# Early-split schedule, parity double-buffering of the first z tiles, and respread MLP interleave in the DLRM tower kernel

A Trainium2 kernel in raw Bass, reviewed for correctness before it was run.

## The reference

~~~python
import numpy as np
import jax
import jax.numpy as jnp
def _softmax(x, axis=-1):
    return jax.nn.softmax(x, axis=axis)
def _gelu(x):
    return jax.nn.gelu(x, approximate=True)
def _silu(x):
    return jax.nn.silu(x)
def _sigmoid(x):
    return jax.nn.sigmoid(x)
def _layernorm(x, axis=-1, eps=1e-05):
    m = jnp.mean(x, axis=axis, keepdims=True)
    v = jnp.var(x, axis=axis, keepdims=True)
    return (x - m) / jnp.sqrt(v + eps)
def _scatter_add(tgt, idx, src, axis=0):
    return tgt.at[idx].add(src)
def _segment_sum(src, seg, n):
    return jax.ops.segment_sum(src, seg, n)
kernel_name = 'mk_dlrm_tower_d1_rec_r8_cf8154'
def setup_inputs(seed: int=0):
    np.random.seed(seed)
    _w = jnp.asarray
    def _rec_inputs():
        import jax
        import jax.numpy as jnp
        _tk = jax.random.key(seed)
        dense_ctx = jax.random.normal(jax.random.fold_in(_tk, 190), (2048, 16), jnp.float32)
        ids = jnp.stack([jax.random.randint(jax.random.fold_in(_tk, 200 + f), (2048,), 0, v, jnp.int32) for f, v in enumerate([1250, 1250, 125000, 125000, 125000, 1250, 1000, 125000, 12500, 12500, 1000, 1250, 125000, 1250, 12500, 1250, 12500, 12500, 1000, 1000, 1250, 1000, 125000, 12500, 12500, 1250, 1250, 1000, 1250, 12500, 1000, 1250, 12500, 1000, 1250, 12500, 1000, 12500, 1250, 1250])], axis=1)
        tbl_0 = 0.05 * jax.random.normal(jax.random.fold_in(_tk, 500 + 0), (1250, 32), jnp.float32)
        tbl_1 = 0.05 * jax.random.normal(jax.random.fold_in(_tk, 500 + 1), (1250, 32), jnp.float32)
        tbl_2 = 0.05 * jax.random.normal(jax.random.fold_in(_tk, 500 + 2), (125000, 32), jnp.float32)
        tbl_3 = 0.05 * jax.random.normal(jax.random.fold_in(_tk, 500 + 3), (125000, 32), jnp.float32)
        tbl_4 = 0.05 * jax.random.normal(jax.random.fold_in(_tk, 500 + 4), (125000, 32), jnp.float32)
        tbl_5 = 0.05 * jax.random.normal(jax.random.fold_in(_tk, 500 + 5), (1250, 32), jnp.float32)
        tbl_6 = 0.05 * jax.random.normal(jax.random.fold_in(_tk, 500 + 6), (1000, 32), jnp.float32)
        tbl_7 = 0.05 * jax.random.normal(jax.random.fold_in(_tk, 500 + 7), (125000, 32), jnp.float32)
        tbl_8 = 0.05 * jax.random.normal(jax.random.fold_in(_tk, 500 + 8), (12500, 32), jnp.float32)
        tbl_9 = 0.05 * jax.random.normal(jax.random.fold_in(_tk, 500 + 9), (12500, 32), jnp.float32)
        tbl_10 = 0.05 * jax.random.normal(jax.random.fold_in(_tk, 500 + 10), (1000, 32), jnp.float32)
        tbl_11 = 0.05 * jax.random.normal(jax.random.fold_in(_tk, 500 + 11), (1250, 32), jnp.float32)
        tbl_12 = 0.05 * jax.random.normal(jax.random.fold_in(_tk, 500 + 12), (125000, 32), jnp.float32)
        tbl_13 = 0.05 * jax.random.normal(jax.random.fold_in(_tk, 500 + 13), (1250, 32), jnp.float32)
        tbl_14 = 0.05 * jax.random.normal(jax.random.fold_in(_tk, 500 + 14), (12500, 32), jnp.float32)
        tbl_15 = 0.05 * jax.random.normal(jax.random.fold_in(_tk, 500 + 15), (1250, 32), jnp.float32)
        tbl_16 = 0.05 * jax.random.normal(jax.random.fold_in(_tk, 500 + 16), (12500, 32), jnp.float32)
        tbl_17 = 0.05 * jax.random.normal(jax.random.fold_in(_tk, 500 + 17), (12500, 32), jnp.float32)
        tbl_18 = 0.05 * jax.random.normal(jax.random.fold_in(_tk, 500 + 18), (1000, 32), jnp.float32)
        tbl_19 = 0.05 * jax.random.normal(jax.random.fold_in(_tk, 500 + 19), (1000, 32), jnp.float32)
        tbl_20 = 0.05 * jax.random.normal(jax.random.fold_in(_tk, 500 + 20), (1250, 32), jnp.float32)
        tbl_21 = 0.05 * jax.random.normal(jax.random.fold_in(_tk, 500 + 21), (1000, 32), jnp.float32)
        tbl_22 = 0.05 * jax.random.normal(jax.random.fold_in(_tk, 500 + 22), (125000, 32), jnp.float32)
        tbl_23 = 0.05 * jax.random.normal(jax.random.fold_in(_tk, 500 + 23), (12500, 32), jnp.float32)
        tbl_24 = 0.05 * jax.random.normal(jax.random.fold_in(_tk, 500 + 24), (12500, 32), jnp.float32)
        tbl_25 = 0.05 * jax.random.normal(jax.random.fold_in(_tk, 500 + 25), (1250, 32), jnp.float32)
        tbl_26 = 0.05 * jax.random.normal(jax.random.fold_in(_tk, 500 + 26), (1250, 32), jnp.float32)
        tbl_27 = 0.05 * jax.random.normal(jax.random.fold_in(_tk, 500 + 27), (1000, 32), jnp.float32)
        tbl_28 = 0.05 * jax.random.normal(jax.random.fold_in(_tk, 500 + 28), (1250, 32), jnp.float32)
        tbl_29 = 0.05 * jax.random.normal(jax.random.fold_in(_tk, 500 + 29), (12500, 32), jnp.float32)
        tbl_30 = 0.05 * jax.random.normal(jax.random.fold_in(_tk, 500 + 30), (1000, 32), jnp.float32)
        tbl_31 = 0.05 * jax.random.normal(jax.random.fold_in(_tk, 500 + 31), (1250, 32), jnp.float32)
        tbl_32 = 0.05 * jax.random.normal(jax.random.fold_in(_tk, 500 + 32), (12500, 32), jnp.float32)
        tbl_33 = 0.05 * jax.random.normal(jax.random.fold_in(_tk, 500 + 33), (1000, 32), jnp.float32)
        tbl_34 = 0.05 * jax.random.normal(jax.random.fold_in(_tk, 500 + 34), (1250, 32), jnp.float32)
        tbl_35 = 0.05 * jax.random.normal(jax.random.fold_in(_tk, 500 + 35), (12500, 32), jnp.float32)
        tbl_36 = 0.05 * jax.random.normal(jax.random.fold_in(_tk, 500 + 36), (1000, 32), jnp.float32)
        tbl_37 = 0.05 * jax.random.normal(jax.random.fold_in(_tk, 500 + 37), (12500, 32), jnp.float32)
        tbl_38 = 0.05 * jax.random.normal(jax.random.fold_in(_tk, 500 + 38), (1250, 32), jnp.float32)
        tbl_39 = 0.05 * jax.random.normal(jax.random.fold_in(_tk, 500 + 39), (1250, 32), jnp.float32)
        _rk = jax.random.fold_in(_tk, 7)
        W_top1 = 0.0354441 * jax.random.normal(jax.random.fold_in(_tk, 801), (796, 512), jnp.float32)
        W_top2 = 0.0441942 * jax.random.normal(jax.random.fold_in(_tk, 802), (512, 256), jnp.float32)
        W_top3 = 0.0625 * jax.random.normal(jax.random.fold_in(_tk, 803), (256, 1), jnp.float32)
        b_top1 = jnp.zeros((512,), jnp.float32)
        b_top2 = jnp.zeros((256,), jnp.float32)
        return (dense_ctx, ids, tbl_0, tbl_1, tbl_2, tbl_3, tbl_4, tbl_5, tbl_6, tbl_7, tbl_8, tbl_9, tbl_10, tbl_11, tbl_12, tbl_13, tbl_14, tbl_15, tbl_16, tbl_17, tbl_18, tbl_19, tbl_20, tbl_21, tbl_22, tbl_23, tbl_24, tbl_25, tbl_26, tbl_27, tbl_28, tbl_29, tbl_30, tbl_31, tbl_32, tbl_33, tbl_34, tbl_35, tbl_36, tbl_37, tbl_38, tbl_39, W_top1, b_top1, W_top2, b_top2, W_top3)
    dense_ctx, ids, tbl_0, tbl_1, tbl_2, tbl_3, tbl_4, tbl_5, tbl_6, tbl_7, tbl_8, tbl_9, tbl_10, tbl_11, tbl_12, tbl_13, tbl_14, tbl_15, tbl_16, tbl_17, tbl_18, tbl_19, tbl_20, tbl_21, tbl_22, tbl_23, tbl_24, tbl_25, tbl_26, tbl_27, tbl_28, tbl_29, tbl_30, tbl_31, tbl_32, tbl_33, tbl_34, tbl_35, tbl_36, tbl_37, tbl_38, tbl_39, W_top1, b_top1, W_top2, b_top2, W_top3 = _rec_inputs()
    def _L0_rec_setup():
        import jax, jax.numpy as jnp
        import numpy as np
        NUM_FIELDS = 40
        EMBED_DIM = 32
        BATCH = 512
        NUM_PAIRS = NUM_FIELDS * (NUM_FIELDS - 1) // 2
        key = jax.random.key(seed)
        k1, k2 = jax.random.split(key)
        inputs = jax.random.normal(k1, (BATCH, NUM_FIELDS, EMBED_DIM), dtype=jnp.float32)
        std = (2.0 / (EMBED_DIM + EMBED_DIM)) ** 0.5
        bilinear_matrices = jax.random.normal(k2, (NUM_PAIRS, EMBED_DIM, EMBED_DIM), dtype=jnp.float32) * std
        return {'inputs': inputs, 'bilinear_matrices': bilinear_matrices}
    _L0_rec_all = _L0_rec_setup()
    _L0_rec_in = {k: v for k, v in _L0_rec_all.items() if k in ('bilinear_matrices',)}
    del _L0_rec_all
    return {'dense_ctx': dense_ctx, 'ids': ids, 'tbl_0': tbl_0, 'tbl_1': tbl_1, 'tbl_2': tbl_2, 'tbl_3': tbl_3, 'tbl_4': tbl_4, 'tbl_5': tbl_5, 'tbl_6': tbl_6, 'tbl_7': tbl_7, 'tbl_8': tbl_8, 'tbl_9': tbl_9, 'tbl_10': tbl_10, 'tbl_11': tbl_11, 'tbl_12': tbl_12, 'tbl_13': tbl_13, 'tbl_14': tbl_14, 'tbl_15': tbl_15, 'tbl_16': tbl_16, 'tbl_17': tbl_17, 'tbl_18': tbl_18, 'tbl_19': tbl_19, 'tbl_20': tbl_20, 'tbl_21': tbl_21, 'tbl_22': tbl_22, 'tbl_23': tbl_23, 'tbl_24': tbl_24, 'tbl_25': tbl_25, 'tbl_26': tbl_26, 'tbl_27': tbl_27, 'tbl_28': tbl_28, 'tbl_29': tbl_29, 'tbl_30': tbl_30, 'tbl_31': tbl_31, 'tbl_32': tbl_32, 'tbl_33': tbl_33, 'tbl_34': tbl_34, 'tbl_35': tbl_35, 'tbl_36': tbl_36, 'tbl_37': tbl_37, 'tbl_38': tbl_38, 'tbl_39': tbl_39, 'W_top1': W_top1, 'b_top1': b_top1, 'W_top2': W_top2, 'b_top2': b_top2, 'W_top3': W_top3, 'L0_rec_bilinear_matrices': _L0_rec_in['bilinear_matrices']}
def reference(dense_ctx, ids, tbl_0, tbl_1, tbl_2, tbl_3, tbl_4, tbl_5, tbl_6, tbl_7, tbl_8, tbl_9, tbl_10, tbl_11, tbl_12, tbl_13, tbl_14, tbl_15, tbl_16, tbl_17, tbl_18, tbl_19, tbl_20, tbl_21, tbl_22, tbl_23, tbl_24, tbl_25, tbl_26, tbl_27, tbl_28, tbl_29, tbl_30, tbl_31, tbl_32, tbl_33, tbl_34, tbl_35, tbl_36, tbl_37, tbl_38, tbl_39, W_top1, b_top1, W_top2, b_top2, W_top3, L0_rec_bilinear_matrices):
    import jax
    import jax.numpy as jnp
    def _L0_rec_ref(inputs, bilinear_matrices):
        import jax, jax.numpy as jnp
        import numpy as np
        NUM_FIELDS = 40
        EMBED_DIM = 32
        BATCH = 512
        NUM_PAIRS = NUM_FIELDS * (NUM_FIELDS - 1) // 2
        num_fields = inputs.shape[1]
        iidx, jidx = jnp.triu_indices(num_fields, k=1)
        xi = inputs[:, iidx, :]
        xj = inputs[:, jidx, :]
        out = jnp.einsum('bpd,pde,bpe->bp', xi, bilinear_matrices, xj)
        return out
    e = jnp.stack([tbl_0[ids[:, 0]], tbl_1[ids[:, 1]], tbl_2[ids[:, 2]], tbl_3[ids[:, 3]], tbl_4[ids[:, 4]], tbl_5[ids[:, 5]], tbl_6[ids[:, 6]], tbl_7[ids[:, 7]], tbl_8[ids[:, 8]], tbl_9[ids[:, 9]], tbl_10[ids[:, 10]], tbl_11[ids[:, 11]], tbl_12[ids[:, 12]], tbl_13[ids[:, 13]], tbl_14[ids[:, 14]], tbl_15[ids[:, 15]], tbl_16[ids[:, 16]], tbl_17[ids[:, 17]], tbl_18[ids[:, 18]], tbl_19[ids[:, 19]], tbl_20[ids[:, 20]], tbl_21[ids[:, 21]], tbl_22[ids[:, 22]], tbl_23[ids[:, 23]], tbl_24[ids[:, 24]], tbl_25[ids[:, 25]], tbl_26[ids[:, 26]], tbl_27[ids[:, 27]], tbl_28[ids[:, 28]], tbl_29[ids[:, 29]], tbl_30[ids[:, 30]], tbl_31[ids[:, 31]], tbl_32[ids[:, 32]], tbl_33[ids[:, 33]], tbl_34[ids[:, 34]], tbl_35[ids[:, 35]], tbl_36[ids[:, 36]], tbl_37[ids[:, 37]], tbl_38[ids[:, 38]], tbl_39[ids[:, 39]]], axis=1)
    z = _L0_rec_ref(e, L0_rec_bilinear_matrices)
    z = z.reshape(z.shape[0], -1)
    h = jnp.concatenate([z, dense_ctx], axis=1)
    h = jnp.maximum(h @ W_top1 + b_top1, 0.0)
    h = jnp.maximum(h @ W_top2 + b_top2, 0.0)
    y = h @ W_top3
    return y
_drawn_inputs = setup_inputs
def setup_inputs(seed=0):
    import zlib
    import numpy as np
    out = dict(_drawn_inputs(seed))
    spreads = {'b_top1': (0.0, 0.1), 'b_top2': (0.0, 0.1)}
    factors = {'tbl_0': 3.523,
     'tbl_1': 3.296,
     'tbl_2': 3.39,
     'tbl_3': 2.961,
     'tbl_4': 3.248,
     'tbl_5': 3.002,
     'tbl_6': 3.388,
     'tbl_7': 3.264,
     'tbl_8': 3.118,
     'tbl_9': 2.999,
     'tbl_10': 3.266,
     'tbl_11': 3.539,
     'tbl_12': 3.04,
     'tbl_13': 3.287,
     'tbl_14': 3.173,
     'tbl_15': 3.406,
     'tbl_16': 3.178,
     'tbl_17': 3.125,
     'tbl_18': 3.519,
     'tbl_19': 3.349,
     'tbl_20': 3.12,
     'tbl_21': 3.326,
     'tbl_22': 3.273,
     'tbl_23': 3.024,
     'tbl_24': 3.395,
     'tbl_25': 3.437,
     'tbl_26': 3.175,
     'tbl_27': 3.374,
     'tbl_28': 3.236,
     'tbl_29': 3.235,
     'tbl_30': 3.187,
     'tbl_31': 2.984,
     'tbl_32': 3.305,
     'tbl_33': 3.318,
     'tbl_34': 3.321,
     'tbl_35': 3.104,
     'tbl_36': 3.52,
     'tbl_37': 3.415,
     'tbl_38': 3.388,
     'tbl_39': 3.098}
    for name, (base, spread) in spreads.items():
        noise = np.random.default_rng([zlib.crc32(name.encode()), seed]).standard_normal(out[name].shape)
        drawn = base * np.exp(spread * noise) if base else spread * noise
        out[name] = jnp.asarray(drawn.astype(out[name].dtype))
    for name, factor in factors.items():
        out[name] = (out[name] * factor).astype(out[name].dtype)
    return out
~~~

## The kernel before

This version passed the check below.

~~~python
from contextlib import ExitStack
import numpy as np
import concourse.bass as bass
from concourse import mybir
P = 128
BATCH = 2048
FIELDS = 40
EMB = 32
DENSE = 16
HID1 = 512
HID2 = 256
CHUNK = 256
BT = CHUNK // P
CHUNKS = BATCH // CHUNK
PER = P // EMB
BLOCKS = FIELDS // PER
BCOLS = BT * P
GROUPS = [(I, J) for J in range(BLOCKS) for I in range(J + 1)]
NG = len(GROUPS)
FIRST = [J * (J + 1) // 2 for J in range(BLOCKS)]
def members(g):
    I, J = GROUPS[g]
    return range(PER if I < J else PER - 1)
PAIRS = [(PER * I + a, PER * J + s) for g, (I, J) in enumerate(GROUPS) for a in members(g) for s in range(PER)
         if PER * I + a < PER * J + s]
PLACE = {pair: n for n, pair in enumerate(PAIRS)}
WCOLS = (1 + len(PAIRS)) * EMB
PIECE = 30
PIECES = len(PAIRS) // PIECE
RAW = PIECE * EMB
RAW_RING = 4
ZK = 8
ZT = (NG + ZK - 1) // ZK
H1T = HID1 // P
H2T = HID2 // P
E_RING = 5
USES = BLOCKS // E_RING
ROWS_PER_BLOCK = PER * BT
FULL = 16
LEAD = 2
PROD_RING = 3
ALU = mybir.AluOpType
ACT = mybir.ActivationFunctionType
F32 = mybir.dt.float32
F32R = mybir.dt.float32r
I32 = mybir.dt.int32
assert len(PAIRS) == PIECE * PIECES and NG % ZK == ZK - 1 and DENSE == 4 * PER and CHUNKS % 2 == 0
def tile_end(g, a):
    I, J = GROUPS[g]
    return (PLACE[PER * I + a, PER * J + PER - 1] + 2) * EMB
def pieces_of_tile(g, a):
    return (tile_end(g, a) - EMB - 1) // RAW + 1
SPLIT_FIRST = 8
SPLIT_AFTER = [0] * NG
SPLIT_AFTER[0] = SPLIT_AFTER[2] = 3
for g in range(3, NG):
    SPLIT_AFTER[g] = min(1, PIECES - SPLIT_FIRST - sum(SPLIT_AFTER))
SPLIT_BY = [SPLIT_FIRST + sum(SPLIT_AFTER[:g]) for g in range(NG)]
assert all(SPLIT_BY[g] >= pieces_of_tile(g, members(g)[-1]) for g in range(NG))
assert SPLIT_BY[-1] + SPLIT_AFTER[-1] == PIECES
def spread_step(J, half):
    return FIRST[J] + min(1 + half, J)
def turn_step(J):
    return max(FIRST[J] - LEAD, spread_step(J - 1, 1)) if J else 0
def tails_group(J):
    return max(FIRST[J] - 1, 0)
MLP_ITEMS = H1T + H2T + 1
MLP_DEPTH = [ZT] * H1T + [H1T] * H2T + [H2T]
MLP_UNITS = [(n, k) for n in range(MLP_ITEMS) for k in range(MLP_DEPTH[n])]
KEEP_FIRST = 2 * ZK
MLP_AT = {("turn", 0): 4, ("spread", 0, 0): 2, ("spread", 0, 1): 1, ("turn", 1): 3, ("spread", 1, 0): 2,
          ("spread", 1, 1): 2, ("turn", 2): 2, ("spread", 2, 1): 1, ("spread", 3, 1): 1}
for step in range(2, NG):
    if step < KEEP_FIRST and step not in (5, 8) or step > KEEP_FIRST and step % 2:
        MLP_AT["step", step] = min(1, (ZT * H1T if step < KEEP_FIRST else len(MLP_UNITS)) - sum(MLP_AT.values()))
def points():
    for step in range(NG):
        for J in range(BLOCKS):
            if turn_step(J) == step:
                yield "turn", J
            for half in range(2):
                if spread_step(J, half) == step:
                    yield "spread", J, half
        yield "step", step
MLP_PART = {}
given = 0
for point in points():
    MLP_PART[point] = MLP_UNITS[given:given + MLP_AT.get(point, 0)]
    given += MLP_AT.get(point, 0)
assert given == len(MLP_UNITS)
assert all(n >= H1T for step in range(KEEP_FIRST, NG) for n, k in MLP_PART["step", step])
def build_tower(nc, t_ids, tables, t_m, t_w1, t_w2, t_cols, t_dense, t_ident, t_pick, t_spread, t_out):
    with ExitStack() as ctx:
        def sb(name, shape, dt=F32):
            return ctx.enter_context(nc.sbuf_tensor(name, shape, dt))
        def sem(name):
            return ctx.enter_context(nc.semaphore(name))
        W = sb("W", [P, WCOLS], F32R)
        S = sb("S", [P, FIELDS - 1, CHUNK], F32R)
        X = sb("X", [P, BLOCKS, CHUNK])
        E = sb("E", [P, E_RING, BT, PER * EMB])
        HL = sb("HL", [P, 2, 2, CHUNK], F32R)
        prod = sb("prod", [P, PROD_RING, PER, CHUNK])
        z = sb("z", [P, ZT, CHUNK])
        stage = sb("stage", [P, ZT * HID1 + H1T * HID2])
        cols = sb("cols", [P, H1T + 2 * H2T])
        dense = sb("dense", [P, CHUNK])
        idx = [sb(f"idx{p}", [P, BT * FIELDS], I32) for p in range(2)]
        ident = sb("ident", [P, P])
        pick = sb("pick", [P, 2 * EMB - PER])
        spread = sb("spread", [P, PER, P], F32R)
        h1 = sb("h1", [P, H1T, CHUNK])
        h2 = sb("h2", [P, H2T, CHUNK])
        y = sb("y", [1, CHUNK])
        b1, b2, w3 = cols[:, 0:H1T], cols[:, H1T:H1T + H2T], cols[:, H1T + H2T:]
        w1 = stage[:, 0:ZT * HID1].rearrange("p (t h) -> p t h", t=ZT)
        w2 = stage[:, ZT * HID1:].rearrange("p (t h) -> p t h", t=H1T)
        raw = [stage[:, s * RAW:(s + 1) * RAW] for s in range(RAW_RING)]
        assert RAW_RING * RAW <= ZT * HID1 + H1T * HID2
        spread_raw = prod[:, 0, :, 0:P]
        t_ps = ctx.enter_context(nc.psum_tensor("t_ps", [P, 2, PER, CHUNK], F32))
        turn_ps = ctx.enter_context(nc.psum_tensor("turn_ps", [P, 2 * CHUNK], F32))
        z_ps = ctx.enter_context(nc.psum_tensor("z_ps", [P, 2, 2 * CHUNK], F32))
        mlp_ps = ctx.enter_context(nc.psum_tensor("mlp_ps", [P, 2 * CHUNK], F32))
        consts_in = sem("consts_in")
        mlp_in = sem("mlp_in")
        raw_in = [sem(f"raw_in{s}") for s in range(RAW_RING)]
        idx_in = [sem(f"idx_in{p}") for p in range(2)]
        dense_in = sem("dense_in")
        gathered = [sem(f"gathered{s}") for s in range(E_RING)]
        slot_taken = sem("slot_taken")
        y_out = sem("y_out")
        y_free = sem("y_free")
        spread_ready = sem("spread_ready")
        heads_split = sem("heads_split")
        weights_split = sem("weights_split")
        turned = sem("turned")
        spread_done = sem("spread_done")
        turn_free = sem("turn_free")
        tails = sem("tails")
        t_ready = sem("t_ready")
        mul_done = sem("mul_done")
        summed = sem("summed")
        z_kept = sem("z_kept")
        z_last = sem("z_last")
        mlp_ready = sem("mlp_ready")
        mlp_kept = sem("mlp_kept")
        block = ctx.enter_context(nc.Block())
        @block.sync
        def _(sp):
            def load_ids(c, par):
                sp.dma_start(idx[par][:, :], t_ids[c]).then_inc(idx_in[par], FULL)
            def load_piece(n):
                s = n % RAW_RING
                if n >= RAW_RING:
                    sp.wait_ge(weights_split, n - RAW_RING + 1)
                sp.dma_start(raw[s], t_m[:, n * RAW:(n + 1) * RAW]).then_inc(raw_in[s], FULL)
            def load_dense(c):
                sp.dma_start(dense[:, :], t_dense[c]).then_inc(dense_in, FULL)
            def store_y(c):
                sp.wait_ge(mlp_kept, (c + 1) * MLP_ITEMS)
                sp.dma_start(t_out[c], y[:, :]).then_inc(y_out, FULL)
                sp.wait_ge(y_out, (c + 1) * FULL)
                sp.sem_inc(y_free, 1)
            load_ids(0, 0)
            sp.sem_inc(y_free, 1)
            sp.dma_start(ident[:, :], t_ident).then_inc(consts_in, FULL)
            sp.dma_start(spread_raw, t_spread).then_inc(consts_in, FULL)
            for n in range(RAW_RING):
                load_piece(n)
            load_ids(1, 1)
            sp.dma_start(pick[:, :], t_pick).then_inc(consts_in, FULL)
            sp.dma_start(cols[:, :], t_cols).then_inc(consts_in, FULL)
            load_dense(0)
            for n in range(RAW_RING, PIECES):
                load_piece(n)
            sp.wait_ge(weights_split, PIECES)
            sp.dma_start(w1, t_w1.rearrange("(t p) h -> p t h", p=P)).then_inc(mlp_in, FULL)
            sp.dma_start(w2, t_w2.rearrange("(t p) h -> p t h", p=P)).then_inc(mlp_in, FULL)
            with sp.Fori(0, CHUNKS // 2 - 1) as pair:
                for par in range(2):
                    c = 2 * pair + par
                    sp.wait_ge(turned, (c + 1) * BLOCKS)
                    load_ids(c + 2, par)
                    sp.wait_ge(z_last, c + 1)
                    load_dense(c + 1)
                    store_y(c)
            sp.wait_ge(z_last, CHUNKS - 1)
            load_dense(CHUNKS - 1)
            store_y(CHUNKS - 2)
            store_y(CHUNKS - 1)
            sp.wait_ge(y_out, CHUNKS * FULL)
        @block.gpsimd
        def _(pool):
            def gather_chunk(c, par, first):
                for J in range(BLOCKS):
                    if not first or J >= E_RING:
                        pool.wait_ge(turned, c * BLOCKS + J - E_RING + 1)
                        pool.sem_inc(slot_taken, 1)
                    for bt in range(BT):
                        for s in range(PER):
                            f = J * PER + s
                            pool.indirect_dma_start(
                                out=E[:, J % E_RING, bt, s * EMB:(s + 1) * EMB], out_offset=None,
                                in_=tables[f],
                                in_offset=bass.IndirectOffsetOnAxis(
                                    ap=idx[par][:, bt * FIELDS + f:bt * FIELDS + f + 1], axis=0),
                            ).then_inc(gathered[J % E_RING], FULL)
            for par in range(2):
                pool.wait_ge(idx_in[par], FULL)
                gather_chunk(par, par, par == 0)
            with pool.Fori(1, CHUNKS // 2) as pair:
                for par in range(2):
                    pool.wait_ge(idx_in[par], (pair + 1) * FULL)
                    pool.sem_inc(slot_taken, 1)
                    gather_chunk(2 * pair + par, par, False)
        @block.tensor
        def _(pe):
            def turn(c, J, first):
                pe.wait_ge(gathered[J % E_RING], (c * USES + J // E_RING + 1) * ROWS_PER_BLOCK * FULL)
                if not first or J > 0:
                    pe.wait_ge(turn_free, c * 3 * BLOCKS + 3 * J)
                for bt in range(BT):
                    last = pe.transpose(turn_ps[:, bt * P:(bt + 1) * P], E[:, J % E_RING, bt, :], ident[:, :])
                last.then_inc(turned, 1)
            def spread_half(c, J, half):
                if half == 0:
                    pe.wait_ge(tails, c * BLOCKS + J + 1)
                pe.wait_ge(turn_free, c * 3 * BLOCKS + 3 * J + 1 + half)
                for n in range(2):
                    last = pe.matmul(turn_ps[:, n * CHUNK:(n + 1) * CHUNK], spread[:, 2 * half + n, :],
                                     HL[:, J % 2, half, :], start=True, stop=True)
                last.then_inc(spread_done, 1)
            def transform(c, g, first):
                I, J = GROUPS[g]
                if g >= 2:
                    pe.wait_ge(mul_done, c * NG + g - 1)
                if I == J:
                    pe.wait_ge(turn_free, c * 3 * BLOCKS + 3 * J + 3)
                if first:
                    pe.wait_ge(weights_split, pieces_of_tile(g, members(g)[-1]))
                for a in members(g):
                    end = tile_end(g, a)
                    last = pe.matmul(t_ps[:, g % 2, a, :], W[:, end - P:end], S[:, PER * I + a, :],
                                     start=True, stop=True)
                last.then_inc(t_ready, 1)
            def sum_pairs(c, g):
                T, k = g // ZK, g % ZK
                pe.wait_ge(mul_done, c * NG + g + 1)
                if k == 0 and T >= 2:
                    pe.wait_ge(z_kept, c * (ZT - 1) + T - 1)
                for a in members(g):
                    peers = [h for h in range(T * ZK, min((T + 1) * ZK, NG)) if a in members(h)]
                    last = pe.matmul(z_ps[a * EMB:(a + 1) * EMB, T % 2, 0:CHUNK],
                                     pick[:, EMB - PER - PER * k:2 * EMB - PER - PER * k],
                                     prod[:, g % PROD_RING, a, :], start=(g == peers[0]), stop=(g == peers[-1]))
                last.then_inc(summed, 1)
            def mlp_matmul(done, n, k):
                if n == 0 and k == 0:
                    pe.wait_ge(mlp_in, 2 * FULL)
                    pe.wait_ge(z_kept, done * (ZT - 1))
                if n == 0 and k == ZT - 1:
                    pe.wait_ge(z_last, done)
                if n > 0 and k == 0:
                    pe.wait_ge(mlp_kept, (done - 1) * MLP_ITEMS + n)
                if n < H1T:
                    out, weights, x = mlp_ps[:, 0:CHUNK], w1[:, k, n * P:(n + 1) * P], z[:, k, :]
                elif n < H1T + H2T:
                    m = n - H1T
                    out, weights, x = mlp_ps[:, 0:CHUNK], w2[:, k, m * P:(m + 1) * P], h1[:, k, :]
                else:
                    out, weights, x = mlp_ps[0:1, 0:CHUNK], w3[:, k:k + 1], h2[:, k, :]
                last = pe.matmul(out, weights, x, start=(k == 0), stop=(k == MLP_DEPTH[n] - 1))
                if k == MLP_DEPTH[n] - 1:
                    last.then_inc(mlp_ready, 1)
            def mlp_after(c, first, *point):
                if not first:
                    for n, k in MLP_PART[point]:
                        mlp_matmul(c, n, k)
            def chunk(c, first):
                for step in range(NG + 2):
                    for J in range(BLOCKS):
                        if turn_step(J) == step:
                            turn(c, J, first)
                            mlp_after(c, first, "turn", J)
                        for half in range(2):
                            if spread_step(J, half) == step:
                                spread_half(c, J, half)
                                mlp_after(c, first, "spread", J, half)
                    if step < NG:
                        transform(c, step, first)
                    if step >= 2:
                        sum_pairs(c, step - 2)
                    if step < NG:
                        mlp_after(c, first, "step", step)
            pe.wait_ge(consts_in, 4 * FULL)
            pe.wait_ge(spread_ready, 1)
            chunk(0, True)
            with pe.Fori(1, CHUNKS) as c:
                chunk(c, False)
            for n, k in MLP_UNITS:
                mlp_matmul(CHUNKS, n, k)
        @block.scalar
        def _(act):
            def split_heads(n):
                s = n % RAW_RING
                act.wait_ge(raw_in[s], (n // RAW_RING + 1) * FULL)
                nc.scalar.activation(W[:, EMB + n * RAW:EMB + (n + 1) * RAW], raw[s], ACT.Copy).then_inc(heads_split, 1)
            def keep_turned(c, J):
                src = turn_ps[:, 0:CHUNK]
                act.wait_ge(turned, c * BLOCKS + J + 1)
                nc.scalar.activation(X[:, J, :], src, ACT.Copy)
                nc.scalar.activation(HL[0:P // 2, J % 2, 0, :], src[0:P // 2, :], ACT.Copy)
                nc.scalar.activation(HL[P // 2:P, J % 2, 1, :], src[P // 2:P, :], ACT.Copy).then_inc(turn_free, 1)
            def keep_spread(c, J, half):
                f = J * PER + 2 * half
                kept = min(f + 2, FIELDS - 1) - f
                act.wait_ge(spread_done, c * 2 * BLOCKS + 2 * J + half + 1)
                nc.scalar.activation(S[:, f:f + kept, :], turn_ps[:, 0:kept * CHUNK].rearrange(
                    "p (f b) -> p f b", f=kept), ACT.Copy).then_inc(turn_free, 1)
            def keep_z(c, T):
                act.wait_ge(summed, c * NG + (T + 1) * ZK)
                nc.scalar.activation(z[:, T, :], z_ps[:, T % 2, 0:CHUNK], ACT.Copy).then_inc(z_kept, 1)
            def keep_mlp(done, n):
                act.wait_ge(mlp_ready, (done - 1) * MLP_ITEMS + n + 1)
                if n < H1T:
                    out = nc.scalar.activation(h1[:, n, :], mlp_ps[:, 0:CHUNK], ACT.Relu, bias=b1[:, n:n + 1])
                elif n < H1T + H2T:
                    m = n - H1T
                    out = nc.scalar.activation(h2[:, m, :], mlp_ps[:, 0:CHUNK], ACT.Relu, bias=b2[:, m:m + 1])
                else:
                    act.wait_ge(y_free, done)
                    out = nc.scalar.activation(y[:, :], mlp_ps[0:1, 0:CHUNK], ACT.Copy)
                out.then_inc(mlp_kept, 1)
            def keep_mlp_after(c, first, *point):
                if not first:
                    for n, k in MLP_PART[point]:
                        if k == MLP_DEPTH[n] - 1:
                            keep_mlp(c, n)
            def chunk(c, first):
                for step in range(NG + 2):
                    for J in range(BLOCKS):
                        if turn_step(J) == step:
                            keep_turned(c, J)
                            keep_mlp_after(c, first, "turn", J)
                        for half in range(2):
                            if spread_step(J, half) == step:
                                keep_spread(c, J, half)
                                keep_mlp_after(c, first, "spread", J, half)
                    if step >= 2 and (step - 2) % ZK == ZK - 1 and step - 2 >= ZK:
                        keep_z(c, (step - 2) // ZK)
                    if step == KEEP_FIRST:
                        keep_z(c, 0)
                    if step < NG:
                        keep_mlp_after(c, first, "step", step)
                        if first:
                            for n in range(SPLIT_BY[step], SPLIT_BY[step] + SPLIT_AFTER[step]):
                                split_heads(n)
            act.wait_ge(consts_in, 4 * FULL)
            nc.scalar.activation(spread[:, :, :], spread_raw, ACT.Copy).then_inc(spread_ready, 1)
            for n in range(SPLIT_FIRST):
                split_heads(n)
            chunk(0, True)
            with act.Fori(1, CHUNKS) as c:
                chunk(c, False)
            for n in range(MLP_ITEMS):
                keep_mlp(CHUNKS, n)
        @block.vector
        def _(dve):
            def split_tails(n):
                part = slice(EMB + n * RAW, EMB + (n + 1) * RAW)
                dve.wait_ge(heads_split, n + 1)
                nc.vector.tensor_tensor(W[P // 2:P, part], raw[n % RAW_RING][P // 2:P, :], W[P // 2:P, part].bitcast(F32),
                                        ALU.subtract).then_inc(weights_split, 1)
            def take_tails(c, J):
                dve.wait_ge(turn_free, c * 3 * BLOCKS + 3 * J + 1)
                low, high = slice(0, P // 2), slice(P // 2, P)
                nc.vector.tensor_tensor(HL[high, J % 2, 0, :], X[low, J, :], HL[low, J % 2, 0, :].bitcast(F32),
                                        ALU.subtract)
                nc.vector.tensor_tensor(HL[low, J % 2, 1, :], X[high, J, :], HL[high, J % 2, 1, :].bitcast(F32),
                                        ALU.subtract).then_inc(tails, 1)
            def multiply(c, g):
                J, n = GROUPS[g][1], len(members(g))
                dve.wait_ge(t_ready, c * NG + g + 1)
                if g >= PROD_RING:
                    dve.wait_ge(summed, c * NG + g - PROD_RING + 1)
                nc.vector.tensor_tensor(prod[:, g % PROD_RING, 0:n, :], t_ps[:, g % 2, 0:n, :],
                                        X[:, J, :].unsqueeze(1).broadcast_to([P, n, CHUNK]),
                                        ALU.mult).then_inc(mul_done, 1)
            def chunk(c, first):
                for g in range(NG):
                    for J in range(BLOCKS):
                        if tails_group(J) == g:
                            take_tails(c, J)
                    multiply(c, g)
                    if first:
                        for n in range(SPLIT_BY[g], SPLIT_BY[g] + SPLIT_AFTER[g]):
                            split_tails(n)
                dve.wait_ge(summed, (c + 1) * NG)
                dve.wait_ge(dense_in, (c + 1) * FULL)
                nc.vector.tensor_tensor(z[:, ZT - 1, :], z_ps[:, (ZT - 1) % 2, 0:CHUNK], dense[:, :],
                                        ALU.add).then_inc(z_last, 1)
            nc.vector.memset(W[:, 0:EMB].bitcast(F32), 0.0)
            for n in range(SPLIT_FIRST):
                split_tails(n)
            chunk(0, True)
            with dve.Fori(1, CHUNKS) as c:
                chunk(c, False)
def pair_index(i, j):
    return i * FIELDS - i * (i + 1) // 2 + j - i - 1
def laid_out(inputs):
    ids = np.asarray(inputs["ids"]).reshape(CHUNKS, BT, P, FIELDS).transpose(0, 2, 1, 3)
    arrays = {"ids": np.ascontiguousarray(ids.reshape(CHUNKS, P, BT * FIELDS))}
    for f in range(FIELDS):
        arrays[f"tbl_{f}"] = np.ascontiguousarray(inputs[f"tbl_{f}"])
    M = np.asarray(inputs["L0_rec_bilinear_matrices"])
    W1 = np.asarray(inputs["W_top1"])
    pairs = FIELDS * (FIELDS - 1) // 2
    m = np.stack([M[pair_index(i, j)] for i, j in PAIRS], axis=1)
    w1 = np.zeros((ZT * P, HID1), W1.dtype)
    for g, (I, J) in enumerate(GROUPS):
        for a in members(g):
            for s in range(PER):
                if PER * I + a < PER * J + s:
                    w1[g // ZK * P + EMB * a + PER * (g % ZK) + s] = W1[pair_index(PER * I + a, PER * J + s)]
    x = np.asarray(inputs["dense_ctx"])
    dense = np.zeros((CHUNKS, P, CHUNK), x.dtype)
    for r in range(DENSE):
        row = EMB * (r // PER) + PER * (NG % ZK) + r % PER
        w1[(ZT - 1) * P + row] = W1[pairs + r]
        dense[:, row, :] = x[:, r].reshape(CHUNKS, CHUNK)
    arrays["m"] = np.concatenate([m.reshape(EMB, len(PAIRS) * EMB)] * PER)
    arrays["w1"] = w1
    arrays["dense"] = dense
    arrays["w2"] = np.ascontiguousarray(inputs["W_top2"])
    arrays["cols"] = np.concatenate([np.asarray(inputs[key]).reshape(-1, P) for key in ("b_top1", "b_top2", "W_top3")]).T.copy()
    arrays["ident"] = np.eye(P, dtype=np.float32)
    pick = np.zeros((P, 2 * EMB - PER), np.float32)
    spread = np.zeros((P, PER, P), np.float32)
    for r in range(P):
        pick[r, EMB - PER + r // EMB] = 1
        quadrant, row = divmod(r, EMB)
        for s in range(PER):
            if quadrant % 2 == s % 2:
                head = (quadrant < 2) == (s < 2)
                for q in (0, 2) if head else (1, 3):
                    spread[r, s, q * EMB + row] = 1
    arrays["pick"] = pick
    arrays["spread"] = spread
    return arrays
def kernel(**inputs):
    import concourse.bacc as bacc
    from concourse.bass_utils import run_bass_kernel_spmd
    nc = bacc.Bacc("TRN2", target_bir_lowering=False, num_devices=1)
    arrays = laid_out(inputs)
    ap = {name: nc.dram_tensor(f"in_{name}", a.shape, mybir.dt.from_np(a.dtype), kind="ExternalInput").ap()
          for name, a in arrays.items()}
    out = nc.dram_tensor("out_y", (CHUNKS, 1, CHUNK), F32, kind="ExternalOutput").ap()
    build_tower(nc, ap["ids"], [ap[f"tbl_{f}"] for f in range(FIELDS)], ap["m"], ap["w1"], ap["w2"],
                ap["cols"], ap["dense"], ap["ident"], ap["pick"], ap["spread"], out)
    result = run_bass_kernel_spmd(nc, [{f"in_{name}": a for name, a in arrays.items()}], core_ids=[0])
    return np.asarray(result.results[0]["out_y"]).reshape(BATCH, 1)
~~~

## The change

The change removes the pressure on the tower's first layer to finish early in each chunk. Three of the seven z tiles get a second copy chosen by chunk parity, so `keep_z` can evacuate each PSUM tile as soon as it is summed while the previous chunk's MLP matmuls spread over more steps. The chunk loop is unrolled by two so that parity is static, and a wait on `mlp_kept` closes each chunk. The start-up is also rebalanced: constants load first and fewer weight pieces are split before the first group.

~~~diff
--- before.py
+++ after.py
@@ -49,13 +49,14 @@
     I, J = GROUPS[g]
     return (PLACE[PER * I + a, PER * J + PER - 1] + 2) * EMB
 def pieces_of_tile(g, a):
     return (tile_end(g, a) - EMB - 1) // RAW + 1
-SPLIT_FIRST = 8
+SPLIT_FIRST = 4
 SPLIT_AFTER = [0] * NG
-SPLIT_AFTER[0] = SPLIT_AFTER[2] = 3
-for g in range(3, NG):
-    SPLIT_AFTER[g] = min(1, PIECES - SPLIT_FIRST - sum(SPLIT_AFTER))
+for g, pieces in ((0, 3), (2, 4), (3, 1), (4, 1), (5, 3), (9, 2)):
+    SPLIT_AFTER[g] = pieces
+for g in range(6, NG):
+    SPLIT_AFTER[g] = SPLIT_AFTER[g] or min(1, PIECES - SPLIT_FIRST - sum(SPLIT_AFTER))
 SPLIT_BY = [SPLIT_FIRST + sum(SPLIT_AFTER[:g]) for g in range(NG)]
 assert all(SPLIT_BY[g] >= pieces_of_tile(g, members(g)[-1]) for g in range(NG))
 assert SPLIT_BY[-1] + SPLIT_AFTER[-1] == PIECES
 def spread_step(J, half):
@@ -63,17 +64,20 @@
 def turn_step(J):
     return max(FIRST[J] - LEAD, spread_step(J - 1, 1)) if J else 0
 def tails_group(J):
     return max(FIRST[J] - 1, 0)
+Z_TWICE = 3
+def z_place(T, par):
+    return T + Z_TWICE * par if T < Z_TWICE else T + Z_TWICE
+def keep_step(T):
+    return min((T + 1) * ZK, NG) + 1
 MLP_ITEMS = H1T + H2T + 1
 MLP_DEPTH = [ZT] * H1T + [H1T] * H2T + [H2T]
 MLP_UNITS = [(n, k) for n in range(MLP_ITEMS) for k in range(MLP_DEPTH[n])]
-KEEP_FIRST = 2 * ZK
-MLP_AT = {("turn", 0): 4, ("spread", 0, 0): 2, ("spread", 0, 1): 1, ("turn", 1): 3, ("spread", 1, 0): 2,
-          ("spread", 1, 1): 2, ("turn", 2): 2, ("spread", 2, 1): 1, ("spread", 3, 1): 1}
-for step in range(2, NG):
-    if step < KEEP_FIRST and step not in (5, 8) or step > KEEP_FIRST and step % 2:
-        MLP_AT["step", step] = min(1, (ZT * H1T if step < KEEP_FIRST else len(MLP_UNITS)) - sum(MLP_AT.values()))
+MLP_AT = {("turn", 0): 4, ("spread", 0, 0): 2, ("spread", 0, 1): 1, ("turn", 1): 2, ("spread", 1, 0): 2,
+          ("spread", 1, 1): 2, ("turn", 2): 1}
+for step in range(3, NG, 2):
+    MLP_AT["step", step] = min(1, len(MLP_UNITS) - sum(MLP_AT.values()))
 def points():
     for step in range(NG):
         for J in range(BLOCKS):
             if turn_step(J) == step:
@@ -87,9 +91,9 @@
 for point in points():
     MLP_PART[point] = MLP_UNITS[given:given + MLP_AT.get(point, 0)]
     given += MLP_AT.get(point, 0)
 assert given == len(MLP_UNITS)
-assert all(n >= H1T for step in range(KEEP_FIRST, NG) for n, k in MLP_PART["step", step])
+assert all(n >= H1T for step in range(keep_step(Z_TWICE), NG) for n, k in MLP_PART["step", step])
 def build_tower(nc, t_ids, tables, t_m, t_w1, t_w2, t_cols, t_dense, t_ident, t_pick, t_spread, t_out):
     with ExitStack() as ctx:
         def sb(name, shape, dt=F32):
             return ctx.enter_context(nc.sbuf_tensor(name, shape, dt))
@@ -100,9 +104,9 @@
         X = sb("X", [P, BLOCKS, CHUNK])
         E = sb("E", [P, E_RING, BT, PER * EMB])
         HL = sb("HL", [P, 2, 2, CHUNK], F32R)
         prod = sb("prod", [P, PROD_RING, PER, CHUNK])
-        z = sb("z", [P, ZT, CHUNK])
+        z = sb("z", [P, ZT + Z_TWICE, CHUNK])
         stage = sb("stage", [P, ZT * HID1 + H1T * HID2])
         cols = sb("cols", [P, H1T + 2 * H2T])
         dense = sb("dense", [P, CHUNK])
         idx = [sb(f"idx{p}", [P, BT * FIELDS], I32) for p in range(2)]
@@ -162,16 +166,16 @@
                 sp.dma_start(t_out[c], y[:, :]).then_inc(y_out, FULL)
                 sp.wait_ge(y_out, (c + 1) * FULL)
                 sp.sem_inc(y_free, 1)
             load_ids(0, 0)
+            sp.dma_start(spread_raw, t_spread).then_inc(consts_in, FULL)
+            sp.dma_start(ident[:, :], t_ident).then_inc(consts_in, FULL)
+            sp.dma_start(pick[:, :], t_pick).then_inc(consts_in, FULL)
+            sp.dma_start(cols[:, :], t_cols).then_inc(consts_in, FULL)
             sp.sem_inc(y_free, 1)
-            sp.dma_start(ident[:, :], t_ident).then_inc(consts_in, FULL)
-            sp.dma_start(spread_raw, t_spread).then_inc(consts_in, FULL)
             for n in range(RAW_RING):
                 load_piece(n)
             load_ids(1, 1)
-            sp.dma_start(pick[:, :], t_pick).then_inc(consts_in, FULL)
-            sp.dma_start(cols[:, :], t_cols).then_inc(consts_in, FULL)
             load_dense(0)
             for n in range(RAW_RING, PIECES):
                 load_piece(n)
             sp.wait_ge(weights_split, PIECES)
@@ -254,53 +258,57 @@
                     last = pe.matmul(z_ps[a * EMB:(a + 1) * EMB, T % 2, 0:CHUNK],
                                      pick[:, EMB - PER - PER * k:2 * EMB - PER - PER * k],
                                      prod[:, g % PROD_RING, a, :], start=(g == peers[0]), stop=(g == peers[-1]))
                 last.then_inc(summed, 1)
-            def mlp_matmul(done, n, k):
+            def mlp_matmul(done, par, n, k):
                 if n == 0 and k == 0:
                     pe.wait_ge(mlp_in, 2 * FULL)
                     pe.wait_ge(z_kept, done * (ZT - 1))
                 if n == 0 and k == ZT - 1:
                     pe.wait_ge(z_last, done)
                 if n > 0 and k == 0:
                     pe.wait_ge(mlp_kept, (done - 1) * MLP_ITEMS + n)
                 if n < H1T:
-                    out, weights, x = mlp_ps[:, 0:CHUNK], w1[:, k, n * P:(n + 1) * P], z[:, k, :]
+                    out, weights, x = mlp_ps[:, 0:CHUNK], w1[:, k, n * P:(n + 1) * P], z[:, z_place(k, par), :]
                 elif n < H1T + H2T:
                     m = n - H1T
                     out, weights, x = mlp_ps[:, 0:CHUNK], w2[:, k, m * P:(m + 1) * P], h1[:, k, :]
                 else:
                     out, weights, x = mlp_ps[0:1, 0:CHUNK], w3[:, k:k + 1], h2[:, k, :]
                 last = pe.matmul(out, weights, x, start=(k == 0), stop=(k == MLP_DEPTH[n] - 1))
                 if k == MLP_DEPTH[n] - 1:
                     last.then_inc(mlp_ready, 1)
-            def mlp_after(c, first, *point):
+            def mlp_after(c, par, first, *point):
                 if not first:
                     for n, k in MLP_PART[point]:
-                        mlp_matmul(c, n, k)
-            def chunk(c, first):
+                        mlp_matmul(c, 1 - par, n, k)
+            def chunk(c, par, first):
                 for step in range(NG + 2):
                     for J in range(BLOCKS):
                         if turn_step(J) == step:
                             turn(c, J, first)
-                            mlp_after(c, first, "turn", J)
+                            mlp_after(c, par, first, "turn", J)
                         for half in range(2):
                             if spread_step(J, half) == step:
                                 spread_half(c, J, half)
-                                mlp_after(c, first, "spread", J, half)
+                                mlp_after(c, par, first, "spread", J, half)
                     if step < NG:
                         transform(c, step, first)
                     if step >= 2:
                         sum_pairs(c, step - 2)
                     if step < NG:
-                        mlp_after(c, first, "step", step)
+                        mlp_after(c, par, first, "step", step)
+                if not first:
+                    pe.wait_ge(mlp_kept, c * MLP_ITEMS)
             pe.wait_ge(consts_in, 4 * FULL)
             pe.wait_ge(spread_ready, 1)
-            chunk(0, True)
-            with pe.Fori(1, CHUNKS) as c:
-                chunk(c, False)
+            chunk(0, 0, True)
+            with pe.Fori(0, CHUNKS // 2 - 1) as pair:
+                chunk(2 * pair + 1, 1, False)
+                chunk(2 * pair + 2, 0, False)
+            chunk(CHUNKS - 1, 1, False)
             for n, k in MLP_UNITS:
-                mlp_matmul(CHUNKS, n, k)
+                mlp_matmul(CHUNKS, (CHUNKS - 1) % 2, n, k)
         @block.scalar
         def _(act):
             def split_heads(n):
                 s = n % RAW_RING
@@ -317,11 +325,11 @@
                 kept = min(f + 2, FIELDS - 1) - f
                 act.wait_ge(spread_done, c * 2 * BLOCKS + 2 * J + half + 1)
                 nc.scalar.activation(S[:, f:f + kept, :], turn_ps[:, 0:kept * CHUNK].rearrange(
                     "p (f b) -> p f b", f=kept), ACT.Copy).then_inc(turn_free, 1)
-            def keep_z(c, T):
+            def keep_z(c, par, T):
                 act.wait_ge(summed, c * NG + (T + 1) * ZK)
-                nc.scalar.activation(z[:, T, :], z_ps[:, T % 2, 0:CHUNK], ACT.Copy).then_inc(z_kept, 1)
+                nc.scalar.activation(z[:, z_place(T, par), :], z_ps[:, T % 2, 0:CHUNK], ACT.Copy).then_inc(z_kept, 1)
             def keep_mlp(done, n):
                 act.wait_ge(mlp_ready, (done - 1) * MLP_ITEMS + n + 1)
                 if n < H1T:
                     out = nc.scalar.activation(h1[:, n, :], mlp_ps[:, 0:CHUNK], ACT.Relu, bias=b1[:, n:n + 1])
@@ -336,9 +344,9 @@
                 if not first:
                     for n, k in MLP_PART[point]:
                         if k == MLP_DEPTH[n] - 1:
                             keep_mlp(c, n)
-            def chunk(c, first):
+            def chunk(c, par, first):
                 for step in range(NG + 2):
                     for J in range(BLOCKS):
                         if turn_step(J) == step:
                             keep_turned(c, J)
@@ -346,12 +354,11 @@
                         for half in range(2):
                             if spread_step(J, half) == step:
                                 keep_spread(c, J, half)
                                 keep_mlp_after(c, first, "spread", J, half)
-                    if step >= 2 and (step - 2) % ZK == ZK - 1 and step - 2 >= ZK:
-                        keep_z(c, (step - 2) // ZK)
-                    if step == KEEP_FIRST:
-                        keep_z(c, 0)
+                    for T in range(ZT - 1):
+                        if keep_step(T) == step:
+                            keep_z(c, par, T)
                     if step < NG:
                         keep_mlp_after(c, first, "step", step)
                         if first:
                             for n in range(SPLIT_BY[step], SPLIT_BY[step] + SPLIT_AFTER[step]):
@@ -359,11 +366,13 @@
             act.wait_ge(consts_in, 4 * FULL)
             nc.scalar.activation(spread[:, :, :], spread_raw, ACT.Copy).then_inc(spread_ready, 1)
             for n in range(SPLIT_FIRST):
                 split_heads(n)
-            chunk(0, True)
-            with act.Fori(1, CHUNKS) as c:
-                chunk(c, False)
+            chunk(0, 0, True)
+            with act.Fori(0, CHUNKS // 2 - 1) as pair:
+                chunk(2 * pair + 1, 1, False)
+                chunk(2 * pair + 2, 0, False)
+            chunk(CHUNKS - 1, 1, False)
             for n in range(MLP_ITEMS):
                 keep_mlp(CHUNKS, n)
         @block.vector
         def _(dve):
@@ -386,9 +395,9 @@
                     dve.wait_ge(summed, c * NG + g - PROD_RING + 1)
                 nc.vector.tensor_tensor(prod[:, g % PROD_RING, 0:n, :], t_ps[:, g % 2, 0:n, :],
                                         X[:, J, :].unsqueeze(1).broadcast_to([P, n, CHUNK]),
                                         ALU.mult).then_inc(mul_done, 1)
-            def chunk(c, first):
+            def chunk(c, par, first):
                 for g in range(NG):
                     for J in range(BLOCKS):
                         if tails_group(J) == g:
                             take_tails(c, J)
@@ -397,16 +406,18 @@
                         for n in range(SPLIT_BY[g], SPLIT_BY[g] + SPLIT_AFTER[g]):
                             split_tails(n)
                 dve.wait_ge(summed, (c + 1) * NG)
                 dve.wait_ge(dense_in, (c + 1) * FULL)
-                nc.vector.tensor_tensor(z[:, ZT - 1, :], z_ps[:, (ZT - 1) % 2, 0:CHUNK], dense[:, :],
+                nc.vector.tensor_tensor(z[:, z_place(ZT - 1, par), :], z_ps[:, (ZT - 1) % 2, 0:CHUNK], dense[:, :],
                                         ALU.add).then_inc(z_last, 1)
             nc.vector.memset(W[:, 0:EMB].bitcast(F32), 0.0)
             for n in range(SPLIT_FIRST):
                 split_tails(n)
-            chunk(0, True)
-            with dve.Fori(1, CHUNKS) as c:
-                chunk(c, False)
+            chunk(0, 0, True)
+            with dve.Fori(0, CHUNKS // 2 - 1) as pair:
+                chunk(2 * pair + 1, 1, False)
+                chunk(2 * pair + 2, 0, False)
+            chunk(CHUNKS - 1, 1, False)
 def pair_index(i, j):
     return i * FIELDS - i * (i + 1) // 2 + j - i - 1
 def laid_out(inputs):
     ids = np.asarray(inputs["ids"]).reshape(CHUNKS, BT, P, FIELDS).transpose(0, 2, 1, 3)
~~~

## The check

The check is the build for the chip, then a run in the instruction-level simulator with its race detector on. The run must end, and the outputs must be finite and agree with the reference within bounds. The ways it can end:

A. it passes
B. a data race: two accesses to the same memory (SBUF, PSUM or DRAM) that nothing orders, a PSUM bank conflict among them
C. a semaphore race: a wait that different increments can meet, or an increment or clear that is not ordered with a wait and can change what the wait sees
D. deadlock or hang: instructions wait on each other for ever, whether the build finds the cycle, the simulator stops, or the run times out
E. NaN or inf turns up in an output or on the way
F. wrong values: finite, but they differ from the reference by more than the check allows
G. a read of memory that was never written or still holds another tile's data, or an access out of bounds
H. the build refuses the kernel: no space, an operand or instruction that the hardware rules do not allow, or a check of the builder such as low-precision accumulation
I. the chip stops the program with an error

## The review, before the run

**z slots.** `z_place` maps tiles 0..2 to slots 0..2 or 3..5 by parity and tiles 3..6 to slots 6..9, which is the ten allocated.
- Chunks 0, then (1, 2), (3, 4), (5, 6), then 7 carry parities 0, 1, 0, ..., 1. PE reads with `1 - par`, and the tail uses `(CHUNKS - 1) % 2` = 1. All agree.
- Doubled tiles: ACT writes at steps 9, 17 and 25 of chunk c. The old readers of that slot ran on PE in chunk c-1. `act.wait_ge(summed, c * NG + (T + 1) * ZK)` is met by a later PE matmul, so those reads are complete.
- Single tiles: 14 MLP units are placed through `("turn", 2)`, then one at each odd step from 3. Layer 1 has 28 units, so its last (index 27) lands at step 29. Tile 3 is kept at step 33 behind PE's step-33 sum. Tile 6 is written by DVE only after all 55 sums.
- Reads of new data wait for `z_kept` ≥ 6·done and `z_last` ≥ done.

**mlp_ps, one bank.** This is the most delicate ordering. The 38 units end at step 49, where ACT runs `keep_z(c, par, 5)` before `keep_mlp(c, 6)`. The `z_kept` wait therefore no longer proves that the last MLP result was read. The new `pe.wait_ge(mlp_kept, c * MLP_ITEMS)` closes this for every c ≥ 1 and before the tail. Inside a chunk, items are guarded by `(done - 1) * MLP_ITEMS + n`.

**Could the new wait hang?** `keep_mlp(c, 6)` needs `y_free` ≥ c, which is the initial increment plus stores 0..c-2. Store c-2 needs `mlp_kept` ≥ 7(c-1), already reached in the previous chunk. At the tail `y_free` must be 8, which is 1 plus seven stores. There is no cycle.

**z_ps banks.** Tile T ≥ 2 waits for T-1 keeps. Tile 0 is now kept at step 9 and tile 2 first writes at step 18. Tile 0 of the next chunk is ordered behind `z_last` through `mul_done`, and tile 1 through the `z_kept` wait at step 0.

**Split schedule.** First 4, then 3 at g=0, 4 at g=2, 1 at g=3, 1 at g=4, 3 at g=5, one each at 6, 7 and 8, 2 at 9, and one each at 10..14. The total is 26.
- No batch exceeds `RAW_RING` = 4, and piece n needs the tail of piece n-4. ACT's step-2 batch 7..10 needs tails 3..6, done by g=0. Step 3's piece 11 needs tail 7, done at g=2. Step 5's piece 15 needs tail 11, done at g=3. Step 9's piece 20 needs tail 16, done at g=6.
- ACT waits only on earlier DVE groups, so no ring forms. The build assertion holds widely: g=5 needs 3 pieces and has 13, g=10 needs 5 and has 21, and from g=15 all 26 are present.

**Start-up DMAs.** Four constants still increment `consts_in`, and both PE and ACT wait for all 64. `spread_raw` aliases `prod[:, 0]`. DVE's first write there follows `t_ready`, which follows `spread_ready`.

**h1, h2, y.** ACT overwrites h1 and h2 after an `mlp_ready` that follows the old PE reads. The y handshake is unchanged.

**SBUF space.** Bytes per partition: W 99968, S 39936, X 10240, E 5120, HL 4096, prod 12288, z 10240, stage 18432, the rest 11664. The sum is 211984. The Trainium skill's SBUF page gives about 208 KiB usable, or about 212,800, which leaves about 800 bytes. Padding the small tensors (`cols`, `idx`, `pick`) to 128 bytes costs 240 more and still fits. This margin deserves the least trust, since a fourth doubled tile would not fit. PSUM stays at eight banks.

**Loops and numerics.** `Fori(0, 3)` covers chunks 1..6 on PE, ACT and DVE alike. Wait values of the form 2·pair + const were already used on SP and Pool. Arithmetic and accumulation order are unchanged, and every z slot is written before its first read.

Chances: A 89%, B 3%, C 1%, D 2%, E 0.5%, F 1%, G 0.5%, H 2.5%, I 0.5%.

Forecast: A.

## The result

The version passed the check.

## An earlier try

An earlier version of this change failed with a data race:

~~~text
PsumBankConflict: PSUM bank conflict (core 0): PE WRITE(mlp_ps) and the earlier Activation READ(mlp_ps) both use PSUM bank 7, partitions 0-31, and nothing orders them: the earlier instruction is Activation instruction #146 and engine PE is only synchronized with Activation instructions through #145. Two engines may not access one 2048-byte PSUM bank within the same 32-partition quadrant at the same time, reads included and whether or not their bytes overlap (here partitions 0-0 on Activation and 0-127 on PE): the bank is one single-ported RAM per partition and the hardware does not arbitrate. On trn2 the NEFF runs to completion and NRT reports TRAINIUM_NC_ERROR_TYPE_PSUM_COLLISION (NRT_EXEC_COMPLETED_WITH_ERR, code 1004), a colliding read can return corrupted data and a colliding Activation or DVE write is mostly dropped; measured for every pairing of a PE write, an Activation read or write and a DVE read or write in one block, clean across quadrants and across banks. Order the two with a semaphore wait, or put them on different banks. (neuron-cc's scheduler fences such pairs, in a pass concourse does not run; Tile serializes the accesses to each PSUM bank.)
[cut]
~~~

From that version to this one:

~~~diff
--- before.py
+++ after.py
@@ -297,6 +297,8 @@
                         sum_pairs(c, step - 2)
                     if step < NG:
                         mlp_after(c, par, first, "step", step)
+                if not first:
+                    pe.wait_ge(mlp_kept, c * MLP_ITEMS)
             pe.wait_ge(consts_in, 4 * FULL)
             pe.wait_ge(spread_ready, 1)
             chunk(0, 0, True)
~~~

## Why

**What decided it.** The earlier try differs by one statement, and that statement closes the only fault shown. It had no `pe.wait_ge(mlp_kept, c * MLP_ITEMS)` at the end of PE's chunk. The tool reported a PE write to `mlp_ps` against an earlier Activation read, with Activation on partitions 0-0 and PE on 0-127. A one-partition read of `mlp_ps` occurs only in the `y` branch of `keep_mlp`.

**Why the old waits missed it.** The first unit of an MLP pass carries no `mlp_kept` wait, because that wait is under `if n > 0 and k == 0:`. At `n == 0` it waits for `z_kept` to reach `done * (ZT - 1)`.

In the kernel before, that was enough. Its units ended at step 35 and the last `keep_z` ran at step 49, so a `z_kept` from the latter came after the `y` copy in ACT's order.

The new table places 14 units through `("turn", 2)` and 24 at the odd steps 3 to 49. `keep_step(5)` is also 49, and ACT runs the `keep_z` loop before `keep_mlp_after`. The `y` copy is now the last ACT instruction of the chunk, just after the last `keep_z`.

The numbers in the message fit. Counting only `activation` calls from one, the constants, splits and chunk 0 give 1 + 26 + 30 + 20 + 6 = 83, and chunk 1 gives 63, which makes 146. Number 145 is then chunk 1's last `keep_z` and 146 its `y` copy. The tool's counting rule is not shown, so this agreement is an inference.

**What the wait does.** `keep_mlp(c, n)` has run seven times per chunk for chunks 1 to c, so `c * MLP_ITEMS` is met only after the `y` copy. It stands before the next chunk's first unit and before the tail units. Chunk 0 has no MLP work and skips it. The copy also needs `y_free` at `done`, which comes from stores up to `done - 2`, so the new wait closes no cycle.

**z tiles.** Layer 1 now reads `z` until step 29, while tiles 0, 1 and 2 are kept at steps 9, 17 and 25. `z_place` puts these in slots of the other parity, and PE reads with `1 - par`. Tiles 3 to 6 are single. The first is kept at step 33, after `act.wait_ge(summed, c * NG + (T + 1) * ZK)`, and that increment follows the step-29 read in PE's order. With `Z_TWICE` at 2 the step-25 unit would trip the build assertion. A wrong parity would trip no assertion. Neither was run.

**Split schedule.** No batch exceeds the ring of four, and the tails that a head's load waits on come from earlier batches. `SPLIT_BY[g] >= pieces_of_tile(...)` keeps PE from waiting on a piece that DVE splits only after that group's multiply.

**Not settled.** No run of this schedule removed the z doubling or altered the split batches, so those arguments rest on the code. No timing is shown. The SBUF total in the review was not printed by any tool, though the build accepted the layout.

## On a chip

The Trainium skill's PSUM page says that hardware does not arbitrate two engines on one bank and quadrant, so the chip too needs the `y` copy and the next PE write to `mlp_ps` ordered, as the new wait orders them. Whether the schedule saves time on a chip, and what its float32r arithmetic gives there, rests on nothing shown.

## The review in hindsight

The review was right, and the deciding step was the one on `mlp_ps`: "The `z_kept` wait therefore no longer proves that the last MLP result was read." It counted the 38 units to step 49, saw that ACT runs `keep_z` before `keep_mlp` there, and tied the new `pe.wait_ge(mlp_kept, c * MLP_ITEMS)` to exactly that gap. The earlier try failed at this place without the line.

It also followed `y_free` to show that the added wait cannot hang.

One loose end is in the ranking. It called `mlp_ps` the most delicate ordering, then gave the least trust to the SBUF margin, though its chances put a data race (B, 3%) just above a refused build (H, 2.5%). The earlier try shows that the `mlp_ps` handshake was where one missing statement broke the kernel.

## What to carry to other kernels

When work is moved to a later step, list the waits that protected its buffers only because something else happened to run after it, and recount whether that order still holds. A semaphore raised when an instruction completes says nothing of the instruction right behind it. For a PSUM bank used again in the next trip, make the first write of the trip wait on the last read of the one before, even when every later write has its own wait.
